# A change to a kernel

A Trainium2 kernel in Tile. Each change is traced through the code before it is run; then its result is given, and at the end why.

## The reference

~~~python
import numpy as np
import jax
import jax.numpy as jnp
def _softmax(x, axis=-1):
    return jax.nn.softmax(x, axis=axis)
def _gelu(x):
    return jax.nn.gelu(x, approximate=True)
def _silu(x):
    return jax.nn.silu(x)
def _sigmoid(x):
    return jax.nn.sigmoid(x)
def _layernorm(x, axis=-1, eps=1e-5):
    m = jnp.mean(x, axis=axis, keepdims=True)
    v = jnp.var(x, axis=axis, keepdims=True)
    return (x - m) / jnp.sqrt(v + eps)
def _scatter_add(tgt, idx, src, axis=0):
    return tgt.at[idx].add(src)
def _segment_sum(src, seg, n):
    return jax.ops.segment_sum(src, seg, n)
kernel_name = 'mk_adj_resnorm_d2_adj_128_08a8eb'
def setup_inputs(seed: int = 0):
    np.random.seed(seed)
    _w = jnp.asarray
    def _rec_inputs():
        import jax
        import jax.numpy as jnp
        _gk = jax.random.key(seed)
        x = -0.000929 + 1 * jax.random.normal(jax.random.fold_in(_gk, 1), (2708, 128), jnp.float32)
        _w = (1.0 + jnp.arange(2708, dtype=jnp.float32)) ** -0.5
        _w = _w / _w.mean()
        _pij = jnp.clip(0.00590842 * _w[:, None] * _w[None, :], 0.0, 1.0)
        _a = jax.random.uniform(jax.random.fold_in(_gk, 2), (2708, 2708)) < _pij
        _af = _a.astype(jnp.float32)
        adj = _af
        return x, adj
    x, adj = _rec_inputs()
    def _L0_gnn_setup():
        import jax, jax.numpy as jnp
        import numpy as np
        N, D = (8192, 128)
        EDGE_PROB = 0.005
        COS_EPS = 1e-08
        key = jax.random.key(seed)
        kx, ka = jax.random.split(key)
        x = jax.random.normal(kx, (N, D), dtype=jnp.float32)
        adj = (jax.random.uniform(ka, (N, N)) < EDGE_PROB).astype(jnp.float32)
        return {'t': jnp.float32(0.0), 'x': x, 'adj': adj, 'alpha': jnp.float32(0.5), 'beta': jnp.float32(1.0)}
    _L0_gnn_all = _L0_gnn_setup()
    _L0_gnn_in = {k: v for k, v in _L0_gnn_all.items() if k in ('t', 'alpha', 'beta', )}
    del _L0_gnn_all
    def _L1_gnn_setup():
        import jax, jax.numpy as jnp
        import numpy as np
        N_NODE = 4096
        N_FEA_IN = 128
        N_FEA_OUT = 128
        key = jax.random.key(seed)
        k_x, k_a, k_w, k_att = jax.random.split(key, 4)
        stdv_w = 1.0 / np.sqrt(N_FEA_OUT)
        stdv_a = 1.0 / np.sqrt(2 * N_FEA_OUT)
        X = jax.random.normal(k_x, (N_NODE, N_FEA_IN), dtype=jnp.float32)
        A = jax.random.uniform(k_a, (N_NODE, N_NODE), dtype=jnp.float32)
        W = jax.random.uniform(k_w, (N_FEA_IN, N_FEA_OUT), minval=-stdv_w, maxval=stdv_w, dtype=jnp.float32)
        a = jax.random.uniform(k_att, (1, 2 * N_FEA_OUT), minval=-stdv_a, maxval=stdv_a, dtype=jnp.float32)
        return {'X': X, 'A': A, 'W': W, 'a': a}
    _L1_gnn_all = _L1_gnn_setup()
    _L1_gnn_in = {k: v for k, v in _L1_gnn_all.items() if k in ('W', 'a', )}
    del _L1_gnn_all
    return {
        "x": x,
        "adj": adj,
        "L0_gnn_t": _L0_gnn_in["t"],
        "L0_gnn_alpha": _L0_gnn_in["alpha"],
        "L0_gnn_beta": _L0_gnn_in["beta"],
        "L1_gnn_W": _L1_gnn_in["W"],
        "L1_gnn_a": _L1_gnn_in["a"],
    }
def reference(x, adj, L0_gnn_t, L0_gnn_alpha, L0_gnn_beta, L1_gnn_W, L1_gnn_a):
    import jax
    import jax.numpy as jnp
    def _L0_gnn_ref(t, x, adj, alpha, beta):
        import jax, jax.numpy as jnp
        import numpy as np
        N, D = (8192, 128)
        EDGE_PROB = 0.005
        COS_EPS = 1e-08
        deg = jnp.clip(adj.sum(axis=1), 1.0)
        dis = deg ** (-0.5)
        adj_norm = dis[:, None] * adj * dis[None, :]
        diffusion = adj_norm @ x - x
        norms = jnp.maximum(jnp.linalg.norm(x, axis=-1), COS_EPS)
        sim = x @ x.T / (norms[:, None] * norms[None, :])
        attn = jax.nn.softmax(beta * sim * adj, axis=1)
        attn = jax.lax.stop_gradient(attn)
        return diffusion + jax.nn.sigmoid(alpha) * (attn @ x - x)
    def _L1_gnn_ref(X, A, W, a):
        import jax, jax.numpy as jnp
        import numpy as np
        N_NODE = 4096
        N_FEA_IN = 128
        N_FEA_OUT = 128
        XW = jnp.matmul(X, W)
        f = W.shape[1]
        s_col = jnp.matmul(XW, a[0, :f])
        s_row = jnp.matmul(XW, a[0, f:])
        Z1 = jax.nn.leaky_relu(s_row[:, None] + s_col[None, :], negative_slope=0.01)
        den = jnp.exp(Z1)
        num = jnp.matmul(A, den)
        att = jnp.where(num != 0, den / jnp.where(num != 0, num, 1.0), 0.0)
        H = jnp.matmul(A, jnp.matmul(att, XW))
        return H
    x = _layernorm(x + _L0_gnn_ref(L0_gnn_t, x, adj, L0_gnn_alpha, L0_gnn_beta), axis=-1)
    x = _layernorm(x + _L1_gnn_ref(x, adj, L1_gnn_W, L1_gnn_a), axis=-1)
    return x
_drawn_inputs = setup_inputs
def setup_inputs(seed=0):
    import zlib
    import numpy as np
    out = dict(_drawn_inputs(seed))
    spreads = {}
    factors = {}
    for name, (base, spread) in spreads.items():
        noise = np.random.default_rng([zlib.crc32(name.encode()), seed]).standard_normal(out[name].shape)
        drawn = base * np.exp(spread * noise) if base else spread * noise
        out[name] = jnp.asarray(drawn.astype(out[name].dtype))
    for name, factor in factors.items():
        out[name] = (out[name] * factor).astype(out[name].dtype)
    return out
~~~

## The kernel

This version passes the check below. Parts that the changes do not touch are left out, as marked.

~~~python
from contextlib import ExitStack
import concourse.bass as bass
import concourse.tile as tile
from concourse import mybir
from concourse.bass import ts
from concourse.masks import make_identity
from concourse._compat import with_exitstack
F32 = mybir.dt.float32
AF = mybir.ActivationFunctionType
ALU = mybir.AluOpType
AX = mybir.AxisListType
PSUM = bass.MemoryType.PSUM
P = 128
N = 2708
D = 128
NB = (N + P - 1) // P
NP = NB * P
LAST = N - (NB - 1) * P
SW = 512
NS = (N + SW - 1) // SW
LN_EPS = 1e-5
LEAK = 0.01
FAR = -1e30
# ... lines 24 to 30 stand in the diff
LIMIT = 16.0
STEEP = 30.0
@with_exitstack
def grouped(
    ctx: ExitStack,
    tc: tile.TileContext,
    x: bass.AP,
    adj: bass.AP,
    adj_t: bass.AP,
    alpha: bass.AP,
    beta: bass.AP,
    w: bass.AP,
    a_t: bass.AP,
    xw_d: bass.AP,
    g_d: bass.AP,
    out: bass.AP,
):
    nc = tc.nc
    def pool(name, bufs=1, space=None, side="left", stack=ctx):
        kw = {"space": space} if space else {}
        return stack.enter_context(
            tc.tile_pool(name=name, bufs=bufs, side=side, reuse_waits="tile", **kw)
# ... lines 53 to 55 left out
    def width(s):
        return min(SW, N - s * SW)
# ... lines 58 to 70 left out
    ident = const.tile([P, P], F32, name="ident")
    make_identity(nc, ident)
# ... lines 73 to 78 left out
    a_sb = const.tile([P, 2], F32, name="a_sb")
    nc.scalar.dma_start(a_sb, a_t)
    beta_sb = const.tile([P, 1], F32, name="beta_sb")
    nc.scalar.dma_start(beta_sb, beta.to_broadcast([P, 1]))
    gentle = const.tile([P, 1], F32, name="gentle")
    nc.vector.tensor_scalar(gentle, beta_sb, STEEP, -STEEP, ALU.min, ALU.max)
    sig = const.tile([P, 1], F32, name="sig")
    nc.scalar.dma_start(sig, alpha.to_broadcast([P, 1]))
    nc.scalar.activation(sig, sig, AF.Exp, scale=-1.0)
    nc.vector.tensor_scalar(sig, sig, 1.0, None, ALU.add)
    nc.vector.reciprocal(sig, sig)
    wa_bc = const.tile([P, 2, P], F32, name="wa_bc")
    def counted(name, pattern, base, step, size):
        t = const.tile([P, size], F32, name=name)
        nc.gpsimd.iota(
            t, pattern, base=base, channel_multiplier=step,
# ... lines 95 to 101 stand in the diff
    nc.vector.tensor_scalar(pad, node, N - 0.5, 1e6, ALU.is_gt, ALU.mult)
    from_n = const.tile([P, NB], F32, name="from_n")
    nc.vector.tensor_scalar(from_n, node, float(-N), None, ALU.add)
    after_node = const.tile([P, 2], F32, name="after_node")
    nc.vector.tensor_scalar(after_node, node[:, 0:2], 1.0, None, ALU.add)
    after = const.tile([P, P], F32, name="after")
    nc.gpsimd.affine_select(
        out=after, in_=ones, compare_op=ALU.is_gt, fill=0.0, base=0,
        pattern=[[1, P]], channel_multiplier=-1,
    )
    going = const.tile([P, NG, NB], F32, name="going")
    nc.gpsimd.memset(going, 1.0)
    nc.gpsimd.memset(going[:, :, 0], 0.0)
    row0, row1, rest, head = (
        const.tile([P, 1], F32, name=n) for n in ("row0", "row1", "rest", "head")
    )
    nc.vector.tensor_scalar(row0, node[:, 0:1], 0.0, None, ALU.is_equal)
    nc.vector.tensor_scalar(row1, node[:, 0:1], 1.0, None, ALU.is_equal)
    nc.vector.tensor_scalar(rest, node[:, 0:1], 1.5, None, ALU.is_gt)
    nc.vector.tensor_scalar(head, node[:, 0:1], 1.5, None, ALU.is_lt)
    four = const.tile([P, 32], F32, name="four")
    nc.vector.tensor_reduce(four, ident.rearrange("p (q g) -> p g q", q=4), AX.X, ALU.add)
    floor = const.tile([P, 1], F32, name="floor")
    nc.vector.tensor_scalar(floor, node[:, 0:1], 1.0, 0.25, ALU.is_equal, ALU.mult)
    for q in range(1, 4):
        at = small.tile([P, 1], F32, tag="at", name="at")
        nc.vector.tensor_scalar(
            at, node[:, 0:1], 32.0 * q + 1, 0.25, ALU.is_equal, ALU.mult
        )
        nc.vector.tensor_tensor(floor, floor, at, ALU.add)
# ... lines 132 to 134 left out
    cnt = const.tile([P, NS, 2, 2], F32, name="cnt")
# ... lines 136 to 138 left out
    def pinned(engine, op, *args, **kwargs):
        with ExitStack() as e:
            if engine in latest:
                e.enter_context(tc.issue_after(latest[engine].ins))
            latest[engine] = op(*args, **kwargs)
    strict = []
    def mm(op, *args, **kwargs):
        if strict:
            pinned("PE", op, *args, **kwargs)
        else:
            op(*args, **kwargs)
    def dve(op, *args, **kwargs):
        if strict:
            pinned("DVE", getattr(nc.vector, op), *args, **kwargs)
        else:
            getattr(nc.vector, op)(*args, **kwargs)
    def over(t, m, n):
        return t.unsqueeze(2).to_broadcast([P, m, n])
    def along(t, m, n):
        return t.unsqueeze(1).to_broadcast([P, m, n])
    def to_rows(acc, v, nb, ps):
        t = lp.tile([P, SW], F32, tag="to_rows", name="tr_sb", bufs=2)
        if v < nb * P:
            nc.gpsimd.memset(t[:, v : nb * P], 0.0)
        nc.scalar.copy(t[:, :v], acc[:, :v])
        rows = ps.tile([P, SW // P, P], F32, tag="tp", name="tr_ps")
        for b in range(nb):
            mm(nc.tensor.transpose, rows[:, b, :], t[:, ts(b, P)], ident)
        return rows
    def layernorm_stats(h, nb):
# ... lines 169 to 174 left out
        nc.scalar.activation(rstd[:, :nb], mv[:, :nb, 1], AF.Sqrt, bias=eps)
        dve("reciprocal", rstd[:, :nb], rstd[:, :nb])
        return mv, rstd
    def normalized(dst, h, mv, rstd, b, r=P):
        dve(
            "tensor_scalar", dst[:r], h[:r, b, :], mv[:r, b, 0:1], rstd[:r, b : b + 1],
            ALU.subtract, ALU.mult,
# ... lines 182 to 184 left out
    def load_strip(s, pl, pieces=2):
        v = width(s)
        t = pl.tile([P, NB, v if s == NS - 1 else SW], F32, tag="strip", name=f"strip{s}")
        src = adj_t[:, s * SW : s * SW + v].rearrange("(b p) i -> p b i", p=P)
        for k in range(pieces):
            h0, h1 = NB * k // pieces, NB * (k + 1) // pieces
            nc.sync.dma_start(t[:, h0:h1, :v], src[:, h0:h1, :])
# ... lines 192 to 199 left out
    with ExitStack() as es:
# ... lines 201 to 209 left out
        ss = small.tile([P, NB], F32, tag="ss", name="ss", bufs=1)
        strips[order[0]] = load_strip(order[0], strip_a, 4)
        for b0, b1 in parts:
            xs, r = x_sb[:, b0:b1, :], ss[:, b0:b1]
            nc.vector.tensor_tensor(xn[:, b0:b1, :], xs, xs, ALU.mult)
            nc.vector.tensor_reduce(r, xn[:, b0:b1, :], AX.X, ALU.add)
# ... lines 216 to 218 left out
            nc.vector.tensor_tensor(
                xn[:, b0:b1, :], xs, r.unsqueeze(2).to_broadcast([P, b1 - b0, D]), ALU.mult
            )
        for s in range(NS):
            nb = blocks(s)
            tp = ps_tp.tile([P, SW // P, P], F32, tag="tp", name="xn_ps")
            for b in range(nb):
                nc.tensor.transpose(tp[:, b, :], xn[:, s * 4 + b, :], ident)
# ... lines 227 to 230 left out
        def degree(ib):
            z = pn.tile([P, NB * P], F32, tag="row", name="row")
            nc.sync.dma_start(z[:, :N], adj[ts(ib, P), :])
            nc.scalar.activation(
                z[:, :N], z[:, :N], AF.Copy, accum_out=deg[:, ib : ib + 1]
            )
        def attended(s, acc, total):
            v, nb = width(s), blocks(s)
            sums = ps_tp.tile([P, SW // P, P], F32, tag="tp", name="sums")
            for b in range(nb):
                nc.tensor.matmul(
                    sums[:, b, 0:1], total[:, ts(b, P)], ones[:, 0:1], start=True, stop=True
# ... lines 243 to 246 left out
            rows = to_rows(acc, v, nb, ps_tp)
            for b in range(nb):
                ib = s * 4 + b
                r = att[:, ib, :]
                nc.vector.scalar_tensor_tensor(
                    r, rows[:, b, :], rsum[:, b : b + 1], r, ALU.mult, ALU.add
                )
        wt_ps = ps_mm.tile([P, SW], F32, tag="mm", name="wt_ps")
        nc.tensor.transpose(wt_ps[:, :P], w_sb, ident)
        w_t = pa.tile([P, D], F32, name="w_t")
        nc.scalar.copy(w_t, wt_ps[:, :P])
        wa_ps = ps_mm.tile([P, SW], F32, tag="mm", name="wa_ps")
# ... lines 259 to 261 left out
        nc.vector.tensor_copy(wa_bc, wa.unsqueeze(2).to_broadcast([P, 2, P]))
        nc.vector.tensor_tensor(wa, wa, wa, ALU.mult)
        spread_ps = ps_mm.tile([P, SW], F32, tag="mm", name="spread_ps")
# ... lines 265 to 268 left out
        nc.vector.tensor_scalar(up, node[:, 0:2], 0.5, None, ALU.add)
        nc.vector.tensor_scalar(down, node[:, 0:2], -1.0, Q - 0.5, ALU.mult, ALU.add)
        nc.scalar.activation(up, up, AF.Ln)
        nc.scalar.activation(down, down, AF.Ln)
        nc.scalar.activation(spread, spread_ps[:, 0:1], AF.Sqrt)
        nc.vector.tensor_tensor(up, up, down, ALU.subtract)
        nc.vector.tensor_scalar(spread, spread, 0.55, None, ALU.mult)
        nc.vector.tensor_scalar(theta, up, spread, None, ALU.mult)
        for b, far, op in ((0, -100.0, ALU.is_lt), (1, 100.0, ALU.is_gt)):
# ... lines 278 to 280 left out
            nc.vector.tensor_tensor(
                theta[:, b : b + 1], theta[:, b : b + 1], edge, ALU.add
# ... lines 283 to 286 left out
        for n, s in enumerate(order):
            v, nb = width(s), blocks(s)
            st = strips[s]
            if n + 1 < NS:
# ... lines 291 to 294 left out
            total = lp.tile([P, SW], F32, tag="total", name="total", bufs=2)
# ... lines 296 to 298 left out
            for jb in range(NB):
                sim = ps_mm.tile([P, SW], F32, tag="mm", name="sim")
                nc.tensor.matmul(
                    sim[:, :v], xn_t[:, ts(jb, P)], xn_t[:, s * SW : s * SW + v],
# ... lines 303 to 309 left out
                nc.scalar.activation(p_t[:, :v], z[:, :v], AF.Exp, bias=shift)
# ... lines 311 to 315 left out
                nc.gpsimd.tensor_tensor(
                    total[:r, :v], total[:r, :v], p_t[:r, :v], ALU.add
# ... lines 318 to 321 left out
                if jb % 5 == 4 and todo:
                    degree(todo.pop(0))
                if n == NS - 1 and jb == 11:
# ... lines 325 to 328 left out
                if n == NS - 1 and jb in (15, 18, 20, 21):
# ... lines 330 to 332 left out
                    nc.vector.tensor_tensor(
                        xs, xs,
                        dis[:, b0:scaled].unsqueeze(2).to_broadcast([P, scaled - b0, D]),
# ... lines 336 to 356 left out
    def total_early(kb):
        a = nat.tile([P, KEPT * SW], F32, tag="nat", name="nat")
        nc.gpsimd.dma_start(a, adj_t[ts(kb, P), : KEPT * SW])
        for q in range(4):
            mm(
# ... lines 362 to 364 left out
                tile_position=(0, 32 * q), skip_group_check=True,
            )
    def total_kept(kb):
        for q in range(NS - KEPT):
            s = KEPT + q
            mm(
# ... lines 371 to 373 left out
                tile_position=(0, 32 * q), skip_group_check=True,
            )
    def tally(s, src, lim, op, k):
        for h in range(2):
            junk = work2.tile([P, SW], F32, tag="junk", name="junk")
            dve(
                "tensor_scalar", junk[:, : width(s)], src[:, : width(s)], lim[:, h : h + 1], 0.0, op,
                ALU.add, accum_out=cnt[:, s, k, h : h + 1],
# ... lines 382 to 384 left out
    def fill(pattern):
        for c in pattern:
            f, kb = (kept if c == "k" else others).pop(0)
            f(kb)
    nxt_b = late.tile([P, Q], F32, name="nxt_b")
    def spread_out(t, n):
        ps = ps_acc.tile([P, SW], F32, tag="acc", name="spread_ps")
        for c in range(n):
            mm(
                nc.tensor.matmul, ps[:, ts(c, P)], t[:, c : c + 1].to_broadcast([P, P]),
                ident, start=True, stop=True,
            )
        return ps
    def reached(ct_ps):
        nxt = small.tile([P, 2], F32, tag="nxt", name="nxt")
        for h in range(2):
            more = work2.tile([P, SW], F32, tag="junk", name="more")[:, :Q]
            dve("tensor_scalar", more, ct_ps[:, :Q], ct[:, h : h + 1], None, ALU.subtract)
            dve(
                "scalar_tensor_tensor", more, ct_ps[:, Q:], ct[:, 2 + h : 3 + h], more,
                ALU.subtract, ALU.max,
            )
            fits = work2.tile([P, SW], F32, tag="junk", name="fits")[:, :Q]
            dve(
                "tensor_scalar", fits, more, G + 0.5, 0.0, ALU.is_lt, ALU.add,
# ... lines 410 to 415 left out
    for s in range(NS):
        v, nb = width(s), blocks(s)
        if 2 <= s + 1 < NS - 1:
# ... lines 419 to 431 left out
        if s == NS - 1:
            strict.append(s)
        rows = to_rows(acc, v, nb, ps_tp)
        h = work2.tile([P, SW // P, D], F32, tag="h", name="h")
        for b in range(nb):
            ib = s * 4 + b
            dve(
                "scalar_tensor_tensor", h[:, b, :], rows[:, b, :], dis[:, ib : ib + 1], att[:, ib, :],
                ALU.mult, ALU.add,
# ... lines 441 to 446 left out
        if strict:
            fill("ekkk")
        tp = ps_tp.tile([P, SW // P, P], F32, tag="tp", name="x1_ps")
        for b in range(nb):
            mm(nc.tensor.transpose, tp[:, b, :], x1[:, s * 4 + b, :], ident)
# ... lines 452 to 457 left out
        for k, lim, op in ((1, ntheta, ALU.is_ge), (0, theta, ALU.is_le)):
            pb = ps_mm.tile([P, SW], F32, tag="mm", name="sb_ps")
            mm(
# ... lines 461 to 464 left out
            pbs.append(pb)
        if strict:
            dve("tensor_reduce", ct, cnt.rearrange("p s k h -> p (k h) s"), AX.X, ALU.add)
            fill("k")
            ct_ps = spread_out(ct, 4)
            fill("k")
        nc.scalar.activation(sr_b[:, cols], pbs[0][:, :wide], AF.Copy, scale=1.0 - LEAK)
        for pb, dst in zip(pbs, (sr_p, sc_p)):
            for b in range(nb):
                ib = s * 4 + b
                junk = work2.tile([P, P], F32, tag="picked", name="picked", bufs=2)
                dve(
                    "scalar_tensor_tensor", junk, pb[:, ts(b, P)], 1.0, ident, ALU.mult,
# ... lines 478 to 481 left out
        nc.scalar.activation(e2_p[:, mine], low[:, mine], AF.Exp, scale=LEAK)
# ... lines 483 to 486 left out
        pn = ps_mm.tile([P, SW // P, D], F32, tag="mm", name="xw_ps")
        for b in range(nb):
            mm(
                nc.tensor.matmul, pn[:, b, :], x1_t[:, ts(b, P)], w_sb,
# ... lines 491 to 493 left out
        if strict:
            nc.scalar.copy(xw[:, :nb, :], pn[:, :nb, :])
# ... lines 496 to 505 left out
    fill("kekkekkekkekkk")
# ... lines 507 to 512 left out
    tmp = pool("tmp", side="right", stack=sort)
    ps_x = pool("ps_x", 2, PSUM, stack=sort)
    e1_p = tab.tile([P, NB], F32, name="e1_p")
    nc.scalar.activation(e1_p, low, AF.Exp)
    vk = tmp.tile([P, NB], F32, name="vk")
    dve("scalar_tensor_tensor", vk, sr_p, -1.0, pad, ALU.mult, ALU.add)
    vj = tmp.tile([P, NB], F32, name="vj")
    dve("tensor_tensor", vj, sc_p, pad, ALU.add)
    back = tab.tile([P, NB], F32, name="back")
    dve("tensor_tensor", back, live, e2_p, ALU.mult)
    ons = {"k": (3, None), "j": (2, None)}
    for name, (m, _) in ons.items():
        t = tmp.tile([P, m, NB, 32], F32, name=name + "_ons")
        nc.gpsimd.memset(t[:, :, :, NG:], 0.0)
        ons[name] = t
    ends = tmp.tile([P, NG], F32, name="ends")
    dve("tensor_copy", ends[:, 0:1], nxt_b[:, 0:1])
    for g in range(1, NG):
        junk = tmp.tile([P, Q], F32, tag="more", name="junk")
        dve(
            "scalar_tensor_tensor", junk, bound_no, ends[:, g - 1 : g], nxt_b,
            ALU.is_equal, ALU.mult, accum_out=ends[:, g : g + 1],
        )
    thr_ps = ps_x.tile([P, SW], F32, tag="x", name="thr_ps")
    for h in range(2):
        hit = tmp.tile([P, NG], F32, tag=f"hit{h}", name="hit")
        dve(
            "tensor_scalar", hit, ends, after_node[:, h : h + 1], theta[:, h : h + 1],
            ALU.is_equal, ALU.mult,
        )
        mm(
            nc.tensor.matmul, thr_ps[:, :NG], ones, hit, start=(h == 0), stop=(h == 1)
        )
    fill("kkk")
    thr = tmp.tile([P, NG + 1], F32, name="thr")
    nc.gpsimd.memset(thr[:, 0:1], -1e9)
    dve("tensor_copy", thr[:, 1:], thr_ps[:, :NG])
    def beyond(name, v):
        gt = tmp.tile([P, NG + 1, NB], F32, name=name + "_gt")
        dve("tensor_tensor", gt, along(v, NG + 1, NB), over(thr, NG + 1, NB), ALU.is_gt)
        return gt
    def grouped_by(name, gt):
        hot = tmp.tile([P, NG, NB], F32, name=name + "_hot")
        dve("tensor_tensor", hot, gt[:, :NG, :], gt[:, 1:, :], ALU.subtract)
        run = tmp.tile([P, NG, NB], F32, name=name + "_run")
        dve(
            "tensor_tensor_scan",
            run.rearrange("p g b -> p (g b)"), going.rearrange("p g b -> p (g b)"),
            hot.rearrange("p g b -> p (g b)"), 0.0, ALU.mult, ALU.add,
        )
        of = tab.tile([P, NG], F32, name=name + "_of")
        dve("tensor_copy", of, run[:, :, NB - 1])
        ahead = ps_x.tile([P, SW], F32, tag="ahead", name="ahead", bufs=2)
        mm(nc.tensor.matmul, ahead[:, :NG], after, of, start=True, stop=True)
# ... lines 567 to 580 stand in the diff
            dve(
                "tensor_tensor", onp, over(at[:, b0:b1], b1 - b0, P),
                along(col, b1 - b0, P), ALU.is_equal,
            )
            halves += [onp[:, b, :] for b in range(b1 - b0)]
        return halves
    def valued(name, k, hot, val):
        for b in range(NB):
            nc.scalar.activation(
                ons[name][:, k, b, :NG], hot[:, :, b], AF.Identity, scale=val[:, b : b + 1]
            )
    tables = {
        name: (
            ps_x.tile([P, SW], F32, tag="x", name=name + "_tps"),
            tmp.tile([P, 3, P], F32, name=name + "_t"),
            ps_x.tile([P, SW], F32, tag="sel", name=name + "_sel", bufs=2),
# ... lines 597 to 606 stand in the diff
                    ons[name][:, v, b, :], onp[b], start=(b < 4), stop=(b + 4 >= NB),
                    tile_position=(0, 32 * q), skip_group_check=True,
                )
# ... lines 610 to 615 stand in the diff
                start=True, stop=True,
            )
        return sel[:, : 3 * NG].rearrange("p (v n) -> p v n", n=NG)
    def rows_of_table(name, o, n):
        idx = tab.tile([P, NG], mybir.dt.uint32, name=name + "_no")
        dve("tensor_scalar", idx[:n], o[:n, 0, :], float(N), None, ALU.add)
        return idx
    k_gt = beyond("k", vk)
    k_hot, k_run, k_ahead, k_of = grouped_by("k", k_gt)
    valued("k", 1, k_hot, e1_p)
    valued("k", 2, k_hot, e2_p)
    fill("ekkekkee")
    j_gt = beyond("j", vj)
    k_onp = placed("k", k_hot, k_run, k_ahead)
    k_tab = table("k", k_onp, 0, 1, P - G)
# ... lines 631 to 638 stand in the diff
            out=ring[g % RING][P - G :, :],
            out_offset=None,
            in_=adj_t[:, :],
            in_offset=bass.IndirectOffsetOnAxis(ap=k_no[:G, g : g + 1], axis=0),
            bounds_check=NP - 1,
            oob_is_err=False,
        )
    def gather_xw(g):
        nc.gpsimd.indirect_dma_start(
            out=xws[:, g, :],
            out_offset=None,
            in_=xw_d[:, :],
            in_offset=bass.IndirectOffsetOnAxis(ap=j_no[:, g : g + 1], axis=0),
            bounds_check=NP - 1,
            oob_is_err=False,
        )
    j_onp = placed("j", j_hot, j_run, j_ahead)
    carried = tmp.tile([P, 2, SW], F32, name="carried")
    for r0, r1, k, c in ((0, P, 0, early), (0, 64, 1, SW), (64, 96, 1, width(NS - 1))):
        dve(
            "tensor_scalar", carried[r0:r1, k, :c], tot[r0:r1, k, :c], floor[r0:r1], None,
            ALU.max,
        )
    l0.close()
    main = ExitStack()
    ring_p = pool("ring", stack=l1)
    xws = ring_p.tile([P, NG, D], F32, name="xws")
    ring = [ring_p.tile([P, N], F32, name=f"ring{k}") for k in range(RING)]
    for q in range(4):
        nc.sync.dma_start(
            ring[0][:2, q * early : (q + 1) * early],
            carried[32 * q : 32 * q + 2, 0, :early],
        )
    for q in range(NS - KEPT):
        s = KEPT + q
        nc.sync.dma_start(
# ... lines 675 to 681 stand in the diff
    dve("tensor_scalar", kt[:, 1, :], k_tab[:, 2, :], row1, None, ALU.subtract)
    e1_s, e2_s = kt[:, 0, :], kt[:, 1, :]
    j_tab = table("j", j_onp, 0, 2)
    c_s = tab.tile([P, NG], F32, name="c_s")
    dve("tensor_scalar", c_s, j_tab[:, 1, :], LIMIT, -LIMIT, ALU.min, ALU.max)
    dve("tensor_scalar", c_s, c_s, 1.0 - LEAK, None, ALU.mult)
    g_s = tab.tile([P, NG], F32, name="g_s")
    nc.scalar.activation(g_s, c_s, AF.Exp)
    j_no = rows_of_table("j", j_tab, P)
    nc_s = tab.tile([P, NG], F32, name="nc_s")
    dve("tensor_scalar", nc_s, c_s, -1.0, None, ALU.mult)
    g_ps = ps_x.tile([P, SW], F32, tag="ahead", name="g_ps", bufs=2)
    mm(
        nc.tensor.matmul, g_ps[:NG, :P], four[:, :NG], tables["j"][1][:, 1, :],
        start=True, stop=True,
    )
    g_r = tmp.tile([P, P], F32, name="g_r")
    dve("tensor_scalar", g_r[:NG], g_ps[:NG, :P], LIMIT, -LIMIT, ALU.min, ALU.max)
    nc.scalar.activation(g_r[:NG], g_r[:NG], AF.Exp, scale=1.0 - LEAK)
    nc.sync.dma_start(g_d, g_r[:NG, 2:])
    sort.close()
    flow = pool("flow", stack=main)
    m_p = pool("m_p", side="right", stack=l1)
    tails = flow.tile([P, NG, N - TAIL], F32, name="tails")
    ps_num = pool("ps_num", 3, PSUM, stack=l1)
# ... lines 707 to 813 stand in the diff
    mt = turn.tile([P, NB * P], F32, tag="t", name="mt")
    nc.gpsimd.memset(mt[:, N:], 0.0)
    for s, i0, i1 in strips_m:
        eng = nc.vector.tensor_copy if s % 2 else nc.scalar.copy
        eng(mt[:, i0:i1], accs[s][:, : i1 - i0])
    def rows_of(t, b0, n):
        rows = ps_num.tile([P, SW // P, P], F32, tag="num", name="rows")
        for b in range(n):
            nc.tensor.transpose(rows[:, b, :], t[:, ts(b, P)], ident)
        return rows
    for b0 in range(0, NB, 4):
        n = min(4, NB - b0)
        rows = rows_of(mt[:, b0 * P :], b0, n)
        nc.vector.tensor_tensor(
            m_sb[:, b0 : b0 + n, :], rows[:, :n, :], over(back[:, b0 : b0 + n], n, D), ALU.mult
# ... lines 829 to 832 left out
    lens_ps = ps_num.tile([P, SW], F32, tag="num", name="lens_ps")
    nc.tensor.matmul(lens_ps[:, : 2 * NG], ones, lens, start=True, stop=True)
    no = tab.tile([P, 4], F32, name="no")
    nc.vector.tensor_reduce(no[:, 0:1], lens_ps[:, : 2 * NG], AX.X, ALU.max)
    nc.vector.tensor_scalar(no[:, 0:1], no[:, 0:1], G + 0.5, None, ALU.is_gt)
    nc.vector.tensor_reduce(no[:, 1:2], lens_ps[:, NG : 2 * NG], AX.X, ALU.add)
    nc.vector.tensor_scalar(no[:, 1:2], no[:, 1:2], float(N), None, ALU.not_equal)
    wild = tab.tile([P, 3], F32, name="wild")
    for k, src in enumerate((sr_p, sc_p)):
        nc.vector.tensor_reduce(
            wild[:, k : k + 1], src, AX.X, ALU.max, apply_absolute_value=True
        )
    nc.vector.tensor_scalar(wild[:, 2:3], beta_sb, LIMIT / STEEP, None, ALU.mult)
    nc.vector.tensor_reduce(
        no[:, 2:3], wild, AX.X, ALU.max, apply_absolute_value=True
    )
    nc.vector.tensor_scalar(no[:, 2:3], no[:, 2:3], LIMIT, None, ALU.is_gt)
    nc.vector.tensor_reduce(no[:, 3:4], no[:, :3], AX.X, ALU.add)
    no_ps = ps_num.tile([P, SW], F32, tag="num", name="no_ps")
# ... lines 852 to 856 left out
    def rows_at(kb, n, p0, p1):
        return adj_t[kb * P : (kb + n) * P, p0:p1].rearrange("(b p) i -> p b i", p=P)
    last = hp.tile([P, NB, N - TAIL], F32, name="last")
    nc.gpsimd.dma_start(last, rows_at(0, NB, TAIL, N))
    for p0, p1 in PARTS:
        w_ = p1 - p0
        hs = [(h, h + min(SW, w_ - h)) for h in range(0, w_, SW)]
        hacc = [ps_m.tile([P, SW], F32, tag="m", name="h_acc") for _ in hs]
        step = 2048 // w_
        for kb in range(0, NB, step) if p0 < TAIL else (0,):
            n = min(step, NB - kb)
            if p0 < TAIL:
                a = ring[k % RING][:, : n * w_].rearrange("p (b i) -> p b i", b=n)
                k += 1
                nc.sync.dma_start(a, rows_at(kb, n, p0, p1))
            else:
                a, n = last, NB
            for b in range(n):
                for acc, (h0, h1) in zip(hacc, hs):
# ... lines 876 to 880 left out
        ib = p0 // P
# ... lines 882 to 884 left out
        for acc, (h0, h1) in zip(hacc, hs):
            nc.scalar.copy(ht[:, h0:h1], acc[:, : h1 - h0])
        hh = hp.tile([P, 8, D], F32, tag="hh", name="hh")
        for b0 in range(0, nb, 4):
            n = min(4, nb - b0)
            rows = rows_of(ht[:, b0 * P :], b0, n)
            nc.vector.tensor_tensor(
                hh[:, b0 : b0 + n, :], rows[:, :n, :], x1[:, ib + b0 : ib + b0 + n, :], ALU.add
# ... lines 893 to 896 left out
        full = min(nb, N // P - ib)
        nc.scalar.dma_start(
            out[p0 : p0 + full * P, :].rearrange("(b p) d -> p b d", p=P), hh[:, :full, :]
        )
        if full < nb:
            nc.scalar.dma_start(out[p0 + full * P : N, :], hh[:LAST, full, :])
# ... lines 903 to 916 left out
):
    nc = tc.nc
    const = ctx.enter_context(tc.tile_pool(name="const", bufs=1))
    work = ctx.enter_context(tc.tile_pool(name="work", bufs=2))
    small = ctx.enter_context(tc.tile_pool(name="small", bufs=4))
    strip_a = ctx.enter_context(tc.tile_pool(name="strip_a", bufs=1))
    ps_mm = ctx.enter_context(tc.tile_pool(name="ps_mm", bufs=3, space=PSUM))
    ps_acc = ctx.enter_context(tc.tile_pool(name="ps_acc", bufs=2, space=PSUM))
    ps_tp = ctx.enter_context(tc.tile_pool(name="ps_tp", bufs=3, space=PSUM))
    def width(s):
        return min(SW, N - s * SW)
# ... lines 928 to 931 left out
    ident = const.tile([P, P], F32, name="ident")
    make_identity(nc, ident)
# ... lines 934 to 940 left out
    nc.scalar.dma_start(beta_sb, beta.to_broadcast([P, 1]))
    sig = const.tile([P, 1], F32, name="sig")
    nc.scalar.dma_start(sig, alpha.to_broadcast([P, 1]))
    nc.scalar.activation(sig, sig, AF.Exp, scale=-1.0)
    nc.vector.tensor_scalar(sig, sig, 1.0, None, ALU.add)
    nc.vector.reciprocal(sig, sig)
    a_bc = const.tile([P, 2, P], F32, name="a_bc")
    nc.vector.tensor_copy(a_bc, a_sb.unsqueeze(2).to_broadcast([P, 2, P]))
    att = const.tile([P, NB, D], F32, tag="att_den", name="att", bufs=2)
# ... lines 950 to 954 left out
    def strip(s):
        if s not in strips:
# ... lines 957 to 962 left out
            src = adj_t[:, s * SW : s * SW + v].rearrange("(b p) i -> p b i", p=P)
            h = NB // 2
            nc.sync.dma_start(t[:, :h, :v], src[:, :h, :])
            nc.sync.dma_start(t[:, h:, :v], src[:, h:, :])
            strips[s] = t
        return strips[s]
    def to_rows(acc, v, nb):
        t = work.tile([P, SW], F32, tag="to_rows", name="tr_sb")
        if v < nb * P:
            nc.gpsimd.memset(t[:, v : nb * P], 0.0)
        nc.scalar.copy(t[:, :v], acc[:, :v])
        rows = ps_tp.tile([P, SW // P, P], F32, tag="tp", name="tr_ps")
        for b in range(nb):
            nc.tensor.transpose(rows[:, b, :], t[:, ts(b, P)], ident)
        return rows
    def layernorm_stats(h, nb):
# ... lines 979 to 984 left out
        nc.scalar.activation(rstd[:, :nb], mv[:, :nb, 1], AF.Sqrt, bias=eps)
# ... lines 986 to 989 left out
    with tc.tile_pool(name="pa", bufs=1) as pa, tc.tile_pool(
        name="pz", bufs=3
    ) as pz, tc.tile_pool(name="pt", bufs=2) as pt:
# ... lines 993 to 996 left out
        nc.vector.tensor_reduce(ss, xn, AX.X, ALU.add)
# ... lines 998 to 1000 left out
        nc.vector.tensor_tensor(
            xn, x_sb, ss.unsqueeze(2).to_broadcast([P, NB, D]), ALU.mult
        )
        for s in range(NS):
            nb = blocks(s)
            tp = ps_tp.tile([P, SW // P, P], F32, tag="tp", name="xn_ps")
            for b in range(nb):
                nc.tensor.transpose(tp[:, b, :], xn[:, s * 4 + b, :], ident)
# ... lines 1009 to 1012 left out
        for pr in range(NB // 2):
            p_t = pt.tile([P, NB, 2 * P], F32, tag="pT", name="p_t")
            rsum = small.tile([P, 2], F32, tag="rsum", name="rsum")
            for t in range(2):
                ib = 2 * pr + t
                z = pz.tile([P, NP], F32, tag="z", name="z")
                nc.sync.dma_start(z[:, :N], adj[ts(ib, P), :])
                nc.gpsimd.memset(z[:, N:], 0.0)
                nc.scalar.activation(
                    z[:, :N], z[:, :N], AF.Copy, accum_out=deg[:, ib : ib + 1]
                )
                for s in range(NS):
                    v = width(s)
                    sim = ps_mm.tile([P, SW], F32, tag="mm", name="sim")
                    nc.tensor.matmul(
                        sim[:, :v],
                        xn_t[:, ts(ib, P)],
# ... lines 1030 to 1038 left out
                nc.vector.tensor_reduce(nmax, z[:, :N], AX.X, ALU.max, negate=True)
                nc.scalar.activation(
                    z[:, :N], z[:, :N], AF.Exp, bias=nmax, accum_out=rsum[:, t : t + 1]
                )
                for g in range(NS):
                    nb = blocks(g)
                    tp = ps_tp.tile([P, SW // P, P], F32, tag="tp", name="p_ps")
                    for b in range(nb):
                        nc.tensor.transpose(
                            tp[:, b, :], z[:, ts(g * 4 + b, P)], ident
                        )
                    to = p_t[:, g * 4 : g * 4 + nb, ts(t, P)]
                    if g % 2:
                        nc.vector.tensor_copy(to, tp[:, :nb, :])
                    else:
                        nc.scalar.copy(to, tp[:, :nb, :])
# ... lines 1055 to 1063 left out
            rows = to_rows(acc, 2 * P, 2)
            nc.vector.reciprocal(rsum, rsum)
            for t in range(2):
                ib = 2 * pr + t
                r = att[:, ib, :]
                nc.vector.scalar_tensor_tensor(
                    r, rows[:, t, :], rsum[:, t : t + 1], x_sb[:, ib, :],
                    ALU.mult, ALU.subtract,
# ... lines 1072 to 1078 left out
    nc.vector.tensor_tensor(
        x_sb, x_sb, dis.unsqueeze(2).to_broadcast([P, NB, D]), ALU.mult
    )
    strip_pools.append(ctx.enter_context(tc.tile_pool(name="strip_b", bufs=1)))
    late = ctx.enter_context(tc.tile_pool(name="late", bufs=1))
    work2 = ctx.enter_context(tc.tile_pool(name="work2", bufs=2))
# ... lines 1085 to 1094 left out
    for s in range(NS):
# ... lines 1096 to 1106 left out
        rows = to_rows(acc, v, nb)
# ... lines 1108 to 1130 left out
        pw = ps_mm.tile([P, SW], F32, tag="mm", name="xwt_ps")
# ... lines 1132 to 1134 left out
        pn = ps_mm.tile([P, SW // P, D], F32, tag="mm", name="xw_ps")
# ... lines 1136 to 1140 left out
        pp = ps_mm.tile([P, SW // P, 2], F32, tag="mm", name="s_ps")
# ... lines 1142 to 1151 left out
            pb = ps_mm.tile([P, SW], F32, tag="mm", name="sb_ps")
# ... lines 1153 to 1190 left out
    accs = {}
    def weigh(s, jb, r):
        v, nb = width(s), blocks(s)
        if jb == 0:
            accs[s] = ps_acc.tile([P, SW], F32, tag="acc", name="m_acc")
        nc.tensor.matmul(
            accs[s][:, :v], xw[:, jb, :], r, start=(jb == 0), stop=(jb == NB - 1)
        )
        if jb == NB - 1:
            rows = to_rows(accs.pop(s), v, nb)
            nc.vector.tensor_copy(m_sb[:, s * 4 : s * 4 + nb, :], rows[:, :nb, :])
    den = den_columns(0)
    waiting = None
    for n, (s, jb) in enumerate(units):
# ... lines 1205 to 1208 left out
        num = ps_mm.tile([P, SW], F32, tag="mm", name="num")
# ... lines 1210 to 1219 left out
        if waiting is not None:
            weigh(*waiting)
        waiting = (s, jb, ratio(num, s, jb))
    weigh(*waiting)
    for s in range(NS):
# ... lines 1225 to 1235 left out
        rows = to_rows(acc, v, nb)
# ... lines 1237 to 1254 left out
def kernel(x, adj, L0_gnn_t, L0_gnn_alpha, L0_gnn_beta, L1_gnn_W, L1_gnn_a):
# ... lines 1256 to 1271 left out
    args = [
        nc.dram_tensor(n, a.shape, mybir.dt.from_np(a.dtype), kind="ExternalInput").ap()
# ... lines 1274 to 1276 left out
    g_d = nc.dram_tensor("g_d", (NG, G), F32, kind="Internal").ap()
# ... lines 1278 to 1284 left out
~~~

## The check

Each version is built for the chip and then run in the instruction-level simulator with its race detector on. The run must end, and the outputs must be finite and agree with the reference within bounds. A version can fail by a data race, a semaphore race, a deadlock, NaN or inf, wrong values, a read of memory that it has not written, or a refusal by the build. The simulator fills memory that was never written with NaN and refuses most reads of bytes that still belong to an earlier tile. Tile gives a tile its slot at its first write; tiles of one tag take their slots in the order in which the code first writes them, while other ready work may be reordered; a deadlock over slots is found when the kernel is built.

## Change 1, to the kernel above

~~~diff
--- before.py
+++ after.py
@@ -24,7 +24,8 @@
 G = 126
 NG = 24
 Q = 256
-RING = 5
+RING = 4
+LAG = 3
 TAIL = (NS - 1) * SW
 PARTS = ((0, 1024), (1024, 2048), (2048, TAIL), (TAIL, N))
 KEPT = 3
@@ -95,7 +96,7 @@
             allow_small_or_imprecise_dtypes=True,
         )
         return t
-    col = counted("col", [[1, P]], 0, 0, P)
+    col = counted("col", [[1, P]], -1, 0, P)
     bound_no = counted("bound_no", [[1, Q]], 1, 0, Q)
     node = counted("node", [[P, NB]], 0, 1, NB)
     pad = const.tile([P, NB], F32, name="pad")
@@ -567,14 +568,14 @@
         return hot, run, ahead, of
     def placed(name, hot, run, ahead):
         dve(
-            "tensor_tensor", ons[name][:, 0, :, :NG], hot.rearrange("p g b -> p b g"),
-            over(from_n, NB, NG), ALU.mult,
+            "tensor_tensor", ons[name][:, 0, :, :NG].rearrange("p b g -> p g b"), hot,
+            along(from_n, NG, NB), ALU.mult,
         )
         dve("tensor_tensor", run, run, over(ahead[:, :NG], NG, NB), ALU.add)
-        dve("tensor_tensor", run, run, hot, ALU.mult)
+        own = tmp.tile([P, NB, NG], F32, tag="own", name=name + "_own")
+        dve("tensor_tensor", own.rearrange("p b g -> p g b"), run, hot, ALU.mult)
         at = tmp.tile([P, NB], F32, name=name + "_at")
-        dve("tensor_reduce", at, run.rearrange("p g b -> p b g"), AX.X, ALU.add)
-        dve("tensor_scalar", at, at, 1.0, None, ALU.add)
+        dve("tensor_reduce", at, own, AX.X, ALU.add)
         halves = []
         for b0, b1 in ((0, 12), (12, NB)):
             onp = tmp.tile([P, b1 - b0, P], F32, tag=f"onp{b0}", name=f"{name}_onp{b0}")
@@ -597,10 +598,11 @@
         )
         for name in "kj"
     }
-    def table(name, onp, v0, v1, p0=0):
+    def table(name, onp, v0, v1, p0=0, between=""):
         ps, t, sel = tables[name]
-        for v in range(v0, v1):
-            for b in range(NB):
+        halves = ((v, bs) for bs in (range(12), range(12, NB)) for v in range(v0, v1))
+        for v, bs in halves:
+            for b in bs:
                 q = b % 4
                 mm(
                     nc.tensor.matmul, ps[32 * q : 32 * q + 32, ts(v, P)],
@@ -610,6 +612,7 @@
         nc.scalar.copy(
             t[:, v0:v1, :].rearrange("p v n -> p (v n)"), ps[:, v0 * P : v1 * P]
         )
+        fill(between)
         for v in range(v0, v1):
             mm(
                 nc.tensor.matmul, sel[: P - p0, ts(v, NG)], t[:, v, p0:], four[:, :NG],
@@ -631,8 +634,7 @@
     j_hot, j_run, j_ahead, j_of = grouped_by("j", j_gt)
     k_no = rows_of_table("k", k_tab, G)
     valued("j", 1, j_hot, sc_p)
-    table("k", k_onp, 1, 3)
-    fill("eee")
+    table("k", k_onp, 1, 3, between="eee")
     assert not kept and not others, (len(kept), len(others))
     def gather(g):
         nc.gpsimd.indirect_dma_start(
@@ -675,7 +677,7 @@
             ring[0][:2, s * SW : s * SW + width(s)],
             carried[32 * q : 32 * q + 2, 1, : width(s)],
         )
-    for g in range(RING):
+    for g in range(2):
         gather(g)
     kt = tab.tile([P, 2, NG], F32, name="kt")
     dve("tensor_scalar", kt[:, 0, :], k_tab[:, 1, :], row0, None, ALU.add)
@@ -707,107 +709,96 @@
     ps_m = pool("ps_m", 5, PSUM, stack=l1)
     m_sb = m_p.tile([P, NB, D], F32, name="m_sb")
     wt = m_p.tile([P, NG, P], F32, name="wt")
-    g_b = m_p.tile([P, NG, G], F32, name="g_b")
-    def weights(gs, g0, src):
-        for g in gs:
-            dve(
-                "tensor_scalar", wt[:, g, 2:], src[:, g - g0, :], e1_s[:, g : g + 1],
-                e2_s[:, g : g + 1], ALU.mult, ALU.subtract,
-            )
-        rows = wt[:, gs[0] : gs[-1] + 1, 2:]
-        dve("tensor_scalar", rows, rows, 0.0, None, ALU.max)
+    def weights(g, src):
+        pinned(
+            "ACT", nc.scalar.activation, wt[:, g, P - G :], src, AF.Relu,
+            bias=wt[:, g, 1:2], scale=e1_s[:, g : g + 1],
+        )
     gb_ps = ps_num.tile([P, SW], F32, tag="num", name="gb")
     gb = gb_ps[:, : 4 * G].rearrange("p (a b) -> p a b", b=G)
     for g in range(4):
         mm(
             nc.tensor.matmul, gb[:, g, :], g_s[:, g : g + 1].to_broadcast([P, P]),
-            ident[:, 2:], start=True, stop=True,
+            ident[:, P - G :], start=True, stop=True,
         )
     dve("tensor_copy", wt[:, :, 0], e1_s)
     dve("tensor_scalar", wt[:, :, 1], e2_s, -1.0, None, ALU.mult)
-    weights(range(1), 0, gb)
-    weights(range(1, 4), 0, gb)
+    for g in range(4):
+        weights(g, gb[:, g, :])
+        gather_xw(g)
+    for g in range(2, RING):
+        gather(g)
     nc.sync.dma_start(
-        g_b[:, 4:, :], g_d[4:, :].unsqueeze(0).to_broadcast([P, NG - 4, G])
+        wt[:, 4:, P - G :], g_d[4:, :].unsqueeze(0).to_broadcast([P, NG - 4, G])
     )
     strips_m = [(s, s * SW, s * SW + width(s)) for s in range(NS)]
     accs = [ps_m.tile([P, SW], F32, tag="m", name="m_acc") for _ in range(NS - 1)]
     half = 3 * SW
-    logs, nums = {}, {}
-    def log_of(g, i0, i1):
-        return tails[:, g, :] if i0 == TAIL else logs[g][:, i0:i1]
+    parts_m = ((0, half), (half, N))
+    qs = {}
     def multiply(g, s, i0, i1):
-        num = nums[g, s] = ps_num.tile([P, SW], F32, tag="num", name="num")
+        num = ps_num.tile([P, SW], F32, tag="num", name="num")
         mm(
             nc.tensor.matmul, num[:, : i1 - i0], wt[:, g, :], ring[g % RING][:, i0:i1],
             start=True, stop=True,
         )
-    def carry(g, s, i0, i1):
+        dve("tensor_copy", qs[g][:, i0:i1], num[:, : i1 - i0])
+    def carry(g, i0, i1):
         if g + 1 < NG:
-            dve(
-                "tensor_copy", ring[(g + 1) % RING][:2, i0:i1], nums[g, s][:2, : i1 - i0]
-            )
-    def log(g, s, i0, i1):
-        num = nums.pop((g, s))
-        pinned(
-            "ACT", nc.scalar.activation, log_of(g, i0, i1), num[:, : i1 - i0], AF.Ln,
-            bias=head, scale=rest,
-        )
+            dve("tensor_copy", ring[(g + 1) % RING][:2, i0:i1], qs[g][:2, i0:i1])
+    def log(g, i0, i1):
+        t = qs[g][:, i0:i1]
+        pinned("ACT", nc.scalar.activation, t, t, AF.Ln, bias=head, scale=rest)
     def divide(g, i0, i1):
-        t = log_of(g, i0, i1)
+        t = qs[g][:, i0:i1]
         dve(
             "scalar_tensor_tensor", t, sr_b[:, i0:i1], nc_s[:, g : g + 1], t,
             ALU.max, ALU.subtract,
         )
-        pinned("ACT", nc.scalar.activation, t, t, AF.Exp, bias=c_s[:, g : g + 1])
+    def power(g, i0, i1):
+        pinned(
+            "ACT", nc.scalar.activation, quotient(g, i0, i1), qs[g][:, i0:i1], AF.Exp,
+            bias=c_s[:, g : g + 1],
+        )
+    def quotient(g, i0, i1):
+        return tails[:, g, :] if i0 == TAIL else qs[g][:, i0:i1]
     def weigh(g, s, i0, i1):
         mm(
-            nc.tensor.matmul, accs[s][:, : i1 - i0], xws[:, g, :], log_of(g, i0, i1),
+            nc.tensor.matmul, accs[s][:, : i1 - i0], xws[:, g, :], quotient(g, i0, i1),
             start=(g == 0), stop=(g == NG - 1),
         )
-    ready = []
-    def some(n):
-        for _ in range(min(n, len(ready))):
-            weigh(*ready.pop(0))
-    gather_xw(0)
-    gather_xw(1)
-    pairs = [range(1)] + [range(g, min(NG, g + 2)) for g in range(1, NG, 2)]
-    work = [[(g, *m) for g in pair for m in strips_m] for pair in pairs]
-    for n, pair in enumerate(pairs):
-        for g in pair:
-            logs[g] = flow.tile([P, TAIL], F32, tag="q", name="q", bufs=4)
-        for k, item in enumerate(work[n]):
-            if n == 0 or k > 2:
-                multiply(*item)
-                carry(*item)
-            log(*item)
-            if k in (5, 9):
-                some(1)
-            if item[1] == NS - 1:
-                if item[0] + RING < NG:
-                    gather(item[0] + RING)
-                if item[0] + 2 < NG:
-                    gather_xw(item[0] + 2)
-        ahead = work[n + 1][:3] if n + 1 < len(work) else []
-        new = [item[0] for item in work[n + 1][::NS] if item[0] > 3] if ahead else []
-        if new:
-            weights(new, 0, g_b)
-        for item in ahead:
-            multiply(*item)
-        some(len(ready))
-        for g in pair:
-            divide(g, 0, half)
-            divide(g, half, TAIL)
-            divide(g, TAIL, N)
-        for item in ahead:
-            carry(*item)
-        ready = [item for item in work[n] if item[1] < NS - 1]
-        if ahead:
-            some(4)
-    accs.append(ps_num.tile([P, SW], F32, tag="num", name="m_tail"))
-    some(len(ready))
-    for g in range(NG):
-        weigh(g, *strips_m[-1])
+    def weigh_tails(gs):
+        for g in gs:
+            weigh(g, *strips_m[-1])
+    for step in range(NG + LAG):
+        g, before, first = step, step - 1, step - LAG
+        if g < NG:
+            qs[g] = flow.tile([P, N], F32, tag="q", name="q", bufs=LAG + 2)
+        for s, item in enumerate(strips_m):
+            if g < NG:
+                multiply(g, *item)
+                if item[2] == half or s == NS - 1:
+                    carry(g, *parts_m[s // 3])
+            if 0 <= before < NG and s in (1, 3):
+                divide(before, *parts_m[s // 2])
+            if first >= 0 and s < NS - 1:
+                weigh(first, *item)
+        if g < NG:
+            for i0, i1 in parts_m:
+                log(g, i0, i1)
+            if 4 <= g + LAG < NG:
+                weights(g + LAG, wt[:, g + LAG, P - G :])
+            if g + RING < NG:
+                gather(g + RING)
+            if g + 4 < NG:
+                gather_xw(g + 4)
+        if 0 <= before < NG:
+            for i0, i1 in (parts_m[0], (half, TAIL), (TAIL, N)):
+                power(before, i0, i1)
+        if step == NG:
+            accs.append(ps_num.tile([P, SW], F32, tag="num", name="m_tail"))
+            weigh_tails(range(4))
+    weigh_tails(range(4, NG))
     strict.clear()
     main.close()
     turn = pool("turn", stack=l1)
~~~

### Trace

1. Hunks in order.
 - `RING` goes from 5 to 4, and `LAG = 3` is new.
 - `col` starts at -1.
 - `placed` writes through a transposed output view and gets a new tile `own` in `tmp`, without the `+ 1.0`.
 - `table` reorders its matmuls into block halves and takes `between`, used for `fill("eee")`.
 - The first gathers become two.
 - `weights` becomes a ScalarE Relu, and `g_b` is gone; the DMA of `g_d` lands in `wt`.
 - The main loop uses `qs` tiles (tag "q", 5 slots of [P, 2708]) with copies out of PSUM and log in the same step, and lagged divide, power and weigh.

2. `col` and `at`. Formerly `at + 1` was compared with 0..127; now `at` is compared with -1..126. The equality is the same for each element. The printed reader of `col` is `placed` only. This closes.

3. `placed`. The output view "p b g -> p g b" is [P, 24, 22], `hot` is [P, 24, 22], and `along(from_n, NG, NB)` is [P, 24, 22]. `own` is fully written through its view before the reduce over g. It takes 22·24·4 = 2112 bytes in `tmp`. The k and j instances share one tag; the k instance is read by its reduce before the j instance is written. Its effect on peak space cannot be formed from the printed lines.

4. `table`. The generator yields, for `table("k", k_onp, 1, 3, ...)`: (v=1, b 0..11), (v=2, b 0..11), (v=1, b 12..21), (v=2, b 12..21). Formerly v=1 ran b 0..21 entirely before v=2 began.
 The output is `ps[32*q : 32*q+32, ts(v, P)]`, where `ps` is one [P, 512] fp32 tile, exactly one 2 KiB bank. Flags are `start=(b < 4)`, with q = b % 4, so each quadrant sees one start per v.

5. Does v=2's start disturb v=1's open sum? Take quadrant 0.
 - v=1: b=0 (start), 4, 8 accumulate in columns 128..255.
 - v=2: b=0 has start. On the Trainium skill's PSUM page, a first matmul clears the written bits of the whole 2 KiB bank on the quadrants it writes, whichever columns it names. The bits of columns 128..255 in quadrant 0 are cleared; the data stay.
 - v=1: b=12 has no start, finds clear bits, and overwrites. b=16 and b=20 then add.
 The sum of b=0, 4, 8 is gone. Quadrants 1, 2 and 3 lose theirs the same way at v=2, b=1, 2, 3. The PE order is pinned by `mm` under `strict`, so this holds on every schedule. `skip_group_check=True` is in the call, so the group check does not stand in the way.

6. What is lost? For k, v=1 is `e1_p` by slot, so `k_tab[:, 1, :]` is 0 for every node in blocks 0..11 (nodes 0..1535). v=2 (`e2`) had the last start and survives. `table("k", k_onp, 0, 1, ...)` has a single v, so `k_no` is right.
 For `table("j", j_onp, 0, 2)`, v=0 is lost for the same nodes, so `j_no` becomes 0 + N for them, the value an empty slot also gets. v=1 survives.

7. Are the results merely wrong, or not finite? `wt[:, g, 0]` is `e1_s` and `wt[:, g, 1]` is `-e2_s`. The carried row 0 has e1 = 1 and gathers the e1 of passed groups. Row 1 has `-e2_s` = 1 and loses e2 of each passed group. A threshold column's `num` is g·(carried e1) + (remaining e2) + sum of Relu(e1·g − e2).
 With e1 = 0 a neighbour's Relu term is 0, and it never enters the carried e1. A column i whose neighbours all lie below node 1536 therefore has only the remaining e2, which after its last neighbour's group is a total minus its own parts: a rounding residue around zero, possibly negative. This takes row 0 to start at zero, as its role suggests; the lines that build it are left out.

8. Are there such columns? The reference weights edges by (1+index)^-0.5, so about sqrt(1536/2708) = 0.75 of a node's edges fall below 1536. The mean degree is about 16 and the lightest nodes have about 8, so roughly one in ten of those qualifies: many columns. `floor` lifts only totals below 0.25 at the start, not a later residue.

9. `log` is `AF.Ln` with `scale=rest`, `bias=head`, so partitions 2..127 take Ln of the residue: NaN for a negative one, -inf for zero. `divide` subtracts it, giving NaN or +inf; `power` takes Exp, and `weigh` spreads it over all of that column of `accs`. Where every residue happened to be positive, values would be finite and wrong.

10. Ring. `gather(0)`, `gather(1)`, then 2 and 3, then `gather(g + 4)` after `multiply(g)` reads slot g % 4. `carry(g)` writes rows 0..1 of slot (g+1) % 4, last read by `multiply(g-3)`; gathers write rows 2 up. All 24 groups are covered. `gather_xw` covers 0..3, then g+4 up to 23. This closes.

11. `qs`. At step 5 the sixth tile needs the slot of qs[0], whose last reader is `weigh(0, ...)` at step 3. Five slots suffice, with no cycle. `carry` fires at s=2 (columns 0..1535) and s=5, after the copies and before `log` overwrites in place; `divide(before)` at s=1 and 3 takes both halves. `power` comes a step before each `weigh`.

12. `weights`. Groups 0..3 read `gb` in PSUM on ScalarE, which may read it; groups 4..23 are computed at g+3, in place on the DMA'd bytes. The bias column is written by `dve` beforehand. Relu(e1·src − e2) matches the former multiply, subtract and max.

13. Space and PSUM. `q` grows from 4·8192 = 32768 to 5·10832 = 54160 bytes; `g_b` frees 12096 and a ring slot 10832, so the net is -1536. `m_tail` takes a `num` slot at step 24, after every `multiply`; `ps_num` 3 and `ps_m` 5 stay at 8 banks.

14. `fill("eee")` now sits between the copy and the selecting matmuls; the later assertion on `kept` and `others` still sees them emptied. It closes.

15. Weighing. The one certain fault is step 5: an interleaved start erases the written bits of v=1 in k and v=0 in j. It surfaces as Ln of a residue at or below zero, hence NaN or inf on the way, with finite wrong values as the second possibility. The forecast is non-finite values.

Verdict before the run: it produces NaN or inf (chance of passing: 8 in 100).

### Result

The version produced NaN or inf.

~~~text
NonfiniteError: dt.float32@q_3048_set+1536:[[2708, 128], [1, 1172]]_acted has 126 nonfinite elements, 0.0839910409556314%
~~~

## Trying a fix

Step 5 found it. The message's 126 nonfinite elements equal one column on partitions 2..127, the rows step 9 sends through Ln, within columns 1536 up. One `start` per quadrant, at `v0`, must open the bank; later values then overwrite where bits are clear.

~~~diff
--- before.py
+++ after.py
@@ -607,5 +607,5 @@
                 mm(
                     nc.tensor.matmul, ps[32 * q : 32 * q + 32, ts(v, P)],
-                    ons[name][:, v, b, :], onp[b], start=(b < 4), stop=(b + 4 >= NB),
+                    ons[name][:, v, b, :], onp[b], start=(v == v0 and b < 4), stop=(b + 4 >= NB),
                     tile_position=(0, 32 * q), skip_group_check=True,
                 )
~~~

Blocks 0..3 of `v0` clear each quadrant's bits once, before any other sum of that call opens. Columns are disjoint, so the second value's first matmul overwrites and later ones add; both k and j are mended. No space or order changes. The risk is a simulator that treats a write without start differently, or wrong values that the NaN hid; steps 10 to 14 hold, so passing is likely. Chance of passing: 88 in 100.

The patched version passed the check.

The run confirms the patch, which was not run on a chip. It cures the fault for k and j, keeps the interleaved halves and gives up nothing. "must open the bank" is too strong: running each value to its end also worked before the change. That the 126 elements are one column is likely, not shown. "steps 10 to 14 hold" is false for parts of 11 and 13.

## Why change 1 failed

The deciding rule is on the Trainium skill's PSUM page: a matmul with the first flag clears the written bits of its whole 2 KiB bank on the quadrants it writes, and one without it overwrites where a bit is clear. Before the change each v ran to its end before the next start. The page measured this on trn2 with no error raised, so a chip would lose the sums too (not run).

The trace in hindsight. Step 5 decided it, and steps 7 to 9 carried it to the Ln. The message settles the doubt between NaN or inf and finite wrong values.

Step 13 is false in two figures: "4·8192 = 32768" should be 4·10240 = 40960, as `TAIL` is 2560; "the net is -1536" should be -9728 by the same sum.

Step 11 is false in one clause: "`power` comes a step before each `weigh`"; for group g power is issued at step g+1 and weigh of strips 0 to 4 at g+3, two steps apart; the last strip is weighed at step 24 or after the loop. Read as a time, "computed at g+3" in step 12 is false too: step g issues the weights of group g+3. None of these changes the finding.

Step 7's start of row 0 rested on left-out lines, and step 8's count of columns was an estimate. No second fault was named, and the patched version showed none.

To carry over. When a change interleaves accumulations that share a PSUM bank and quadrant, check whether any later start falls inside a sum still open; disjoint columns do not protect it on trn2.
